# A change to a kernel

A Trainium2 kernel in raw Bass. Each change is traced through the code before it is run; then its result is given, and at the end why.

## The inputs

From the reference program:

~~~python
kernel_name = 'mk_flamingo_gated_d1_seqx_r4_2a2c68'
~~~

The reference program's inputs, by name, type and shape:

~~~text
x: float32 [4, 1024, 256]
ctx_1024: float32 [4, 77, 256]
g_xattn: float32 [1]
g_ffn: float32 [1]
L0_xattn_W_q: float32 [256, 256]
L0_xattn_b_q: float32 [256]
L0_xattn_W_k: float32 [256, 256]
L0_xattn_b_k: float32 [256]
L0_xattn_W_v: float32 [256, 256]
L0_xattn_b_v: float32 [256]
L0_xattn_W_o: float32 [256, 256]
L0_xattn_b_o: float32 [256]
L0_ffn_ln_g: float32 [256]
L0_ffn_ln_b: float32 [256]
L0_ffn_Wr: float32 [256, 7]
L0_ffn_W1: float32 [7, 256, 1024]
L0_ffn_W3: float32 [7, 256, 1024]
L0_ffn_W2: float32 [7, 1024, 256]
L0_ffn_W1s: float32 [256, 1024]
L0_ffn_W3s: float32 [256, 1024]
L0_ffn_W2s: float32 [1024, 256]
~~~

## The kernel

This version passes the check below. Parts that the changes do not touch are left out, as marked.

~~~python
from contextlib import ExitStack
import concourse.bass as bass
import concourse.mybir as mybir
F32 = mybir.dt.float32
F32R = mybir.dt.float32r
I32 = mybir.dt.int32
U32 = mybir.dt.uint32
ALU = mybir.AluOpType
ACT = mybir.ActivationFunctionType
AX = mybir.AxisListType
P = 128
B, S, D = 4, 1024, 256
SK = 77
H, DH = 16, 16
FF = 1024
E = 7
CAP = 732
EPS = 1e-5
T = B * S
N = 512
TT = N // P
NB = T // N
KD = D // P
NF = FF // P
NPAIR = H // 2
NG = 2
SLOT = 2 * DH
RT = 122
NR = CAP // RT
HALF = CAP // 2
NTT = T // P
NSL = E * NR
WCOLS = KD * FF
PIECE = 512
NPIECE = 3 * WCOLS // PIECE
# ... lines 36 to 46 stand in the diff
    def __init__(self, i, c):
        self.i, self.c = i, c
        self.n = i * 2 + c
    def at(self, n):
        return isinstance(self.n, int) and self.n == n
    def next(self):
        return Turn(self.i, 1) if self.c == 0 else Turn(self.i + 1, 0)
    def prev(self):
        return Turn(self.i, 0) if self.c == 1 else Turn(self.i - 1, 1)
def first_period(do, b):
# ... lines 57 to 68 left out
    do("transpose_x", n)
    do("maxima", b, 2)
# ... lines 71 to 76 stand in the diff
        do("scores", b, half)
    do("stack", n)
# ... lines 79 to 84 left out
    do("maxima_T", n)
    do("stack_maxima", n)
# ... lines 87 to 92 stand in the diff
    def nxt(step, *args):
        do(step, n, *args)
    def up(k):
        do("up", f, k)
# ... lines 97 to 109 stand in the diff
    up(2)
    do("project", b)
# ... lines 112 to 119 left out
    up(4)
    down(2)
    do("logits", b)
# ... lines 123 to 128 stand in the diff
    down(4)
    down(5)
    nxt("maxima", 3)
# ... lines 132 to 139 stand in the diff
    down(7)
    do("shared_out", f)
def last_period(do, b):
    f = b.prev()
    def up(n, e=f):
# ... lines 145 to 153 stand in the diff
    do("project", b)
# ... lines 155 to 161 left out
    up(5)
    do("logits", b)
# ... lines 164 to 193 stand in the diff
    def do(step, *args):
        if step in steps:
            steps[step](*args)
# ... lines 197 to 216 left out
    return p % 4 // 2
# ... lines 218 to 227 stand in the diff
    if b.at(1):
# ... lines 229 to 236 left out
class Steps:
    def __init__(self, eng, sem, base):
        self.eng, self.sem, self.base, self.k = eng, sem, base, 0
    def did(self, ins):
        self.k += 1
        ins.then_inc(self.sem, 1)
    def wait(self):
        self.eng.wait_ge(self.sem, self.base + self.k)
def build(nc, a, out):
# ... lines 246 to 248 left out
    def sb(name, shape, dt=F32):
        return ctx.enter_context(nc.sbuf_tensor(name, shape, dt))
    KB = 256
    AR = sb("split_operands", [P, 142 * KB], F32R)
    def ar(off_kb, *dims):
        n = 1
        for d in dims:
            n *= d
        v = AR[:, off_kb * KB:off_kb * KB + n]
        names = "abcd"[:len(dims)]
        if len(dims) == 1:
            return v
        return v.rearrange(f"p ({' '.join(names)}) -> p {' '.join(names)}", **dict(zip(names, dims)))
    W0 = ar(0, 2, 3, WCOLS)
    W1_ = ar(48, 2, 3, WCOLS)
# ... lines 264 to 269 left out
    hTs = [ar(130, 2, KD, N), ar(106, 2, KD, N)]
    gT = ar(114, 2, RING, N)
# ... lines 272 to 274 left out
    wrs = sb("router_split", [P, KD, 2 * E], F32R)
# ... lines 276 to 287 left out
    prob = [af(8, 2, N), af(12, 2, N), af(20, 2, N), sb("probabilities", [P, 2, N])]
# ... lines 289 to 297 left out
    stage = [af(0, WCOLS), af(8, WCOLS)]
    xg = [af(16, NR, D), af(22, NR, D)]
    ye = af(28, NR, D)
    rc = sb("recip_den", [P, N])
# ... lines 302 to 304 left out
    ctx_f = af(36, KD, B, SK)
# ... lines 306 to 313 stand in the diff
    bk = sb("bias_k", [P, KD])
    lng = sb("ln_gain", [P, KD])
    lnb = sb("ln_bias", [P, KD])
# ... lines 317 to 328 left out
    tabg = sb("gather_table", [P, NSL], I32)
    tabs = sb("scatter_table", [P, NSL], I32)
    tabw = sb("gate_table", [P, NSL])
    gidx = [sb("gather_now0", [P, NR], I32), sb("gather_now1", [P, NR], I32)]
    sidx = [sb("scatter_now0", [P, NR], I32), sb("scatter_now1", [P, NR], I32)]
    gw = [sb("gates_now0", [P, NR]), sb("gates_now1", [P, NR])]
# ... lines 335 to 371 stand in the diff
    stage_loaded = [sig["stage_loaded0"], sig["stage_loaded1"]]
    shared_loaded = [sig[f"shared_loaded{j}"] for j in range(3)]
    x_loaded = [sig["x_loaded0"], sig["x_loaded1"]]
    out_stored = [sig["out_stored0"], sig["out_stored1"]]
# ... lines 376 to 387 left out
    def matrix(e, m):
        buf = (e.c + m) % 2
        order = [(0, 0), (0, 2), (1, 1)] if buf == 0 else [(0, 1), (1, 0), (1, 2)]
        before = 16 if buf == 0 else 0
        return buf, (e.i * 3 + order.index((e.c, m)) + 1) * 16 + before
    def q_of(b):
        return hTs[0] if b.at(0) else qT
    def apart(eng):
        eng.sem_inc(sig["passed"], 1)
# ... lines 397 to 511 left out
    def _(pool):
        st = Steps(pool, sig["pool_const"], 0)
        def do(ins):
            st.did(ins)
            st.wait()
# ... lines 517 to 523 left out
        do(pool.affine_select(out=kneg, in_=kneg.bitcast(F32), compare_op=ALU.not_equal, fill=-1.0, base=0,
                              pattern=[[-1, H], [0, SK]], channel_multiplier=1))
# ... lines 526 to 528 left out
        do(pool.affine_select(out=lower[:, :], in_=mones[:, :], compare_op=ALU.is_gt, fill=0.0, base=0,
                              pattern=[[1, P]], channel_multiplier=-1))
# ... lines 531 to 573 left out
        def norm2(b):
            pool.wait_ge(sig["rstd2_ready"], b.n)
            pool.wait_ge(sig["mv2_ready"], b.n + 1)
            apart(pool)
            pool.tensor_scalar(vs[1][:, :], mv[1][:, :, 1], 1.0 + EPS, EPS * EPS, ALU.mult, ALU.add)\
# ... lines 579 to 615 stand in the diff
            for t in range(NR):
                pool.indirect_dma_start(xg[e.c][0:RT, t, :], None, zscr,
# ... lines 618 to 627 stand in the diff
            for half in range(2):
                if half == 1 and has_second_next(e):
                    pool.wait_ge(sig["xeT_ready"], (e.n + 1) * 2 * KD)
                    gather(e.next().next())
                pool.wait_ge(sig["acc_done"], T // P + (e.n * 2 + half + 1) * (NR // 2))
# ... lines 633 to 641 left out
    def _(act):
# ... lines 643 to 705 left out
        def attention_hi(b):
            act.wait_ge(sig["attn_done"], (b.n + 1) * NG)
            act.copy(q_of(b)[:, 0, 1], att[:, 1]).then_inc(sig["ah_ready"], 1)
        def transpose_z(b):
            for k in range(KD):
                act.wait_ge(sig["zT_ready"], b.n * KD + k + 1)
                act.activation(hTs[b.c][:, 0, k], bank[z_bank(b) + k][:, :], ACT.Identity, bias=lnb[:, k:k + 1],
# ... lines 713 to 719 stand in the diff
        def up(b, f):
            if f >= 1:
                hidden_hi(b, f - 1)
            act.wait_ge(sig["a_ready"], b.n * NF + f + 1)
            if f >= 2:
                act.wait_ge(sig["gmul_done"], b.n * NF + f - 1)
            act.activation(sil[f % 2], bank[2 * f % 3][:, :], ACT.Silu).then_inc(sig["sil_done"], 1)
        def last_hidden(b):
            hidden_hi(b, NF - 1)
        def split_piece(e, n):
# ... lines 730 to 734 left out
            act.copy(dst, stage[buf][:, j * PIECE:(j + 1) * PIECE]).then_inc(sig["wsplit_hi"], 1)
        def xe_hi(e, g):
            k, half = g % KD, g // KD
            ps = bank[XE_BANK[g] if e.at(0) else 7]
# ... lines 739 to 768 stand in the diff
            for n in range(2 * NF + 1):
                if n >= 1:
                    act.wait_ge(sig["gmul_done"], base + n)
                    act.copy(gT[:, 0, (n - 1) % RING, 0:HALF], gf[:, (n - 1) % 2, 0:HALF]).then_inc(sig["gh_ready"], 1)
                if n < 2 * NF:
                    act.wait_ge(sig["a_ready"], base + n + 1)
# ... lines 775 to 782 left out
    def _(dve):
# ... lines 784 to 822 left out
            st = Steps(dve, sig["dve_s1"], b.n * 7)
# ... lines 824 to 859 left out
            st = Steps(dve, sig["dve_s2"], b.n * 7)
# ... lines 861 to 877 left out
        def transpose_z(b):
            for k in range(KD):
                dve.wait_ge(sig["hl_ready"], b.n * KD + k)
                dve.wait_ge(sig["hh_ready"], b.n * KD + k + 1)
                dve.tensor_scalar(hf[:, :], bank[z_bank(b) + k][:, :], lng[:, k:k + 1], lnb[:, k:k + 1], ALU.mult, ALU.add)\
                   .then_inc(sig["hf_ready"], 1)
                dve.wait_ge(sig["hf_ready"], b.n * KD + k + 1)
                dve.tensor_tensor(hTs[b.c][:, 1, k], hf[:, :], hTs[b.c][:, 0, k].bitcast(F32), ALU.subtract)\
# ... lines 886 to 893 stand in the diff
               .then_inc(sig["gl_ready"], 1)
        def up(b, f):
            if f >= 1:
                hidden_lo(b, f - 1)
            dve.wait_ge(sig["b_ready"], b.n * NF + f + 1)
            dve.wait_ge(sig["sil_done"], b.n * NF + f + 1)
            if f >= 2:
# ... lines 901 to 906 stand in the diff
            for t in range(TT):
                dve.wait_ge(sig["acc_ready"], b.n * TT + t // 2 * 2 + 2)
# ... lines 909 to 992 stand in the diff
            ps = bank[XE_BANK[g] if e.at(0) else 7]
            dve.wait_ge(sig["xe_lo"], e.n * 4 + g)
            dve.wait_ge(sig["xe_hi"], e.n * 4 + g + 1)
            dve.tensor_scalar(hf[:, 0:HALF], ps[:, 0:HALF], lng[:, k:k + 1], lnb[:, k:k + 1], ALU.mult, ALU.add)\
               .then_inc(sig["xe_f"], 1)
# ... lines 998 to 1010 stand in the diff
            dve.tensor_copy(gw[e.c][0:RT, :], tabw[0:RT, bass.ds(e.n * NR, NR)]).then_inc(sig["gw_ready"], 1)
        def split_piece(e, n):
            m, j = n // 4, n % 4
            buf, _ = matrix(e, m)
            dve.wait_ge(sig["wsplit_hi"], e.n * NPIECE + 4 * NSTEP0 + n + 1)
            w = W1_ if e.c == 0 else W0
            cols = slice(j * PIECE, (j + 1) * PIECE)
            dve.tensor_tensor(w[:, 1, m, cols], stage[buf][:, cols], w[:, 0, m, cols].bitcast(F32), ALU.subtract)\
               .then_inc(sig["wsplit_lo"], 1)
        def y_out(e, half):
# ... lines 1021 to 1026 stand in the diff
                dve.tensor_scalar(ye[0:RT, r, :], bank[4 + t][0:RT, 0:D], gw[e.c][0:RT, r:r + 1], None, ALU.mult)\
                   .then_inc(sig["acc_done"], 1)
        def expert(e):
            base = NB * NF + e.n * 2 * NF
            dve.wait_ge(sig["acc_done"], T // P + e.n * NR)
# ... lines 1032 to 1035 left out
            for n in range(2 * NF + 1):
# ... lines 1037 to 1041 left out
                if n < 2 * NF:
# ... lines 1043 to 1045 left out
                    dve.tensor_tensor(gf[:, n % 2, 0:HALF], bank[2 * (n % 2) + 1][:, 0:HALF], sil[n % 2][:, 0:HALF],
                                      ALU.mult).then_inc(sig["gmul_done"], 1)
                if not e.at(E - 1) and n < NPIECE:
                    split_piece(e.next(), n)
                if not e.at(E - 1) and n in XT_AT:
                    xe_lo(e.next(), XT_AT.index(n))
# ... lines 1052 to 1059 stand in the diff
        def three(o, lhs, rhs, first, last):
            pe.matmul(o, lhs[0], rhs[0], start=first, stop=False)
# ... lines 1062 to 1135 left out
        def maxima_T(b):
            pe.wait_ge(sig["m_done"], (b.n + 1) * TT)
            for t in range(TT):
                mm = pe.transpose(bank[maxT_bank(b)][0:H, t * P:(t + 1) * P], mx[:, t], ident[:, :])
            mm.then_inc(sig["mT_ready"], 1)
        def pv(b, p):
            half = p // 4
            if p == 0:
                if b.at(0):
# ... lines 1145 to 1153 stand in the diff
            s = place_in_tile(p)
            for values in (True, False):
                for q in (p, p + 1):
                    for w in range(2):
                        at = column_tile(q, w)
                        mm = pe.matmul(bank[4 + 2 * half + (0 if values else 1)][at:at + SLOT, :],
# ... lines 1160 to 1177 left out
        def scores(b, half):
# ... lines 1179 to 1190 left out
            else:
# ... lines 1192 to 1199 stand in the diff
                    pe.wait_ge(sig["x1_ready"], b.n * TT + t - banks + 1)
                for k in range(KD):
                    mm = three(bank[project_bank(b, t)][:, 0:D], [q_of(b)[:, j, k, t * P:(t + 1) * P] for j in range(2)],
                               [wat[:, j, 3, k] for j in range(2)], k == 0, k == KD - 1)
                mm.then_inc(sig["oproj_ready"], 1)
        def transpose_z(b):
# ... lines 1206 to 1209 left out
            for k in range(KD):
                for t in range(TT):
                    if k == 0:
                        pe.wait_ge(sig["z_ready"], b.n * TT + t + 1)
                    mm = pe.transpose(bank[z_bank(b) + k][:, t * P:(t + 1) * P], zb[:, t, k * P:(k + 1) * P], ident[:, :])
                mm.then_inc(sig["zT_ready"], 1)
        def logits(b):
            if b.at(0):
                pe.wait_ge(sig["wr_ready"], 1)
# ... lines 1219 to 1232 stand in the diff
                pe.wait_ge(sig["wsplit_lo"], 4 * NSTEP0)
            for w, ready in ((0, sig["a_ready"]), (1, sig["b_ready"])):
                if w == 0 and f >= 2:
                    pe.wait_ge(sig["gmul_done"], b.n * NF + f - 1)
                if w == 1 and f >= 1:
                    pe.wait_ge(sig["sil_done"], b.n * NF + f)
                for k in range(KD):
                    mm = three(bank[(2 * f + w) % 3][:, :],
                               [W0[:, j, w, k * FF + f * P:k * FF + (f + 1) * P] for j in range(2)],
                               [hTs[b.c][:, j, k] for j in range(2)], k == 0, k == KD - 1)
                mm.then_inc(ready, 1)
        def down(b, f):
            pe.wait_ge(sig["gl_ready"], b.n * NF + f + 1)
            for t in range(TT):
# ... lines 1247 to 1250 left out
                pe.matmul(o, lhs[0], rhs[1], start=False, stop=False, skip_group_check=True)
# ... lines 1252 to 1283 stand in the diff
                          "logits_T": logits_T, "up": up, "down": down, "count": count, "place": place,
                          "first_tokens": first_tokens})
        def expert(e):
            base = NB * NF + e.n * 2 * NF
            w = W1_ if e.c == 0 else W0
            def down(n):
                half, f = n // NF, n % NF
# ... lines 1291 to 1344 left out
~~~

## The check

Each version is built for the chip and then run in the instruction-level simulator with its race detector on. The run must end, and the outputs must be finite and agree with the reference within bounds. A version can fail by a data race, a semaphore race, a deadlock, NaN or inf, wrong values, a read of memory that it has not written, or a refusal by the build. The simulator fills memory that was never written with NaN and refuses most reads of bytes that still belong to an earlier tile.

## Change 1, to the kernel above

~~~diff
--- before.py
+++ after.py
@@ -36,11 +36,13 @@
 RING = 4
 NCONST = 8
 NQST = 13
-XE_BANK = (1, 3, 4, 5)
+XE_BANK = (3, 4, 5, 3)
 XT_AT = (6, 8, 10, 12)
-OHB = 4
-OHV = 8
-TABLE_AT = 4
+NCHOOSE = 15
+NSLOTS = 10
+NASSIGN = 2 * TT
+NVAL = 3 * NSL
+POOL_PIECES = 8
 NSTEP0 = WCOLS // PIECE
 MAX_HEADS = ((0, 6), (6, 12), (12, 16))
 class Turn:
@@ -71,6 +73,7 @@
     do("maxima", b, 3)
     do("maxima_T", b)
     do("stack_maxima", b)
+    do("route_const")
     do("queries", n)
     do("first_scores", b)
     for half in range(2):
@@ -87,6 +90,9 @@
     do("norm2", b)
     do("transpose_z", b)
     do("first_scores", n)
+    do("logits", b)
+    do("logits_T", b)
+    do("choose", b)
     do("norm", n.next())
 def period(do, b):
     n, f = b.next(), b.prev()
@@ -97,13 +103,16 @@
     def down(k):
         do("down", f, k)
     nxt("keys")
+    if not b.at(1):
+        do("slots", f)
     do("scores", b, 0)
+    if b.at(1):
+        do("count", f)
+        do("counted", f)
+        do("slots", f)
     do("scores", b, 1)
-    if b.at(1):
-        do("logits", f)
     up(0)
-    if b.at(1):
-        do("logits_T", f)
+    do("place", f)
     do("attention_hi", b)
     up(1)
     nxt("transpose_x")
@@ -123,6 +132,7 @@
     up(5)
     do("logits_T", b)
     down(3)
+    do("choose", b)
     nxt("maxima", 1)
     up(6)
     nxt("maxima", 2)
@@ -132,8 +142,10 @@
     up(7)
     nxt("maxima_T")
     nxt("stack_maxima")
+    do("count", b)
     down(6)
     do("last_hidden", f)
+    do("counted", b)
     nxt("first_scores")
     if not b.at(NB - 2):
         do("norm", n.next())
@@ -145,9 +157,11 @@
         do("up", e, n)
     def down(n, e=f):
         do("down", e, n)
+    do("slots", f)
     do("scores", b, 0)
     do("scores", b, 1)
     up(0)
+    do("place", f)
     up(1)
     do("attention_hi", b)
     up(2)
@@ -164,30 +178,32 @@
     down(3)
     up(6)
     do("logits_T", b)
-    do("choose", 0)
+    do("choose", b)
+    do("first_pieces", 0)
     down(4)
     down(5)
     up(7)
+    do("count", b)
+    do("counted", b)
     down(6)
     do("last_hidden", f)
-    do("choose", 1)
+    do("slots", b)
+    do("first_pieces", 1)
     down(7)
     do("shared_out", f)
-    for k in range(NF):
+    up(0, b)
+    do("place", b)
+    do("table")
+    do("first_pieces", 2)
+    for k in range(1, NF):
         up(k, b)
-        if k == 0:
-            do("count")
-        if k == 1:
-            do("slots")
-        do("place", k, 0)
+        if k == NF - 1:
+            do("first_tokens", 0)
         if k >= 2:
             down(k - 2, b)
-        do("place", k, 1)
-        if k == TABLE_AT:
-            do("table")
     do("last_hidden", b)
-    do("first_tokens")
     down(NF - 2, b)
+    do("first_tokens", 1)
     down(NF - 1, b)
     do("shared_out", b)
 def token_blocks(eng, steps):
@@ -218,10 +234,10 @@
 def feature_at(h):
     p, w = h // 2, h % 2
     return h // 8 * P + column_tile(p, w) + place_in_tile(p) * DH
-def placed(k, part):
-    each = -(-2 * NTT // (2 * (TABLE_AT - 2)))
-    m = 2 * (k - 3) + part
-    return min(max(m, 0) * each, 2 * NTT), min(max(m + 1, 0) * each, 2 * NTT)
+def count_bank(b):
+    return 7 if b.at(0) else 4
+def place_bank(b):
+    return 5 if b.at(NB - 1) else 3
 def max_banks(b, t):
     if b.at(0):
         return (0, 1, 2) if t % 2 else (3, 4, 5)
@@ -306,8 +322,7 @@
     ident = sb("ident", [P, P])
     mones = sb("ones", [P, P])
     lower = sb("earlier_tokens", [P, P])
-    lgall = sb("logit_parts", [P, NTT, 2 * E])
-    lgs = sb("logits_T", [2 * E, N])
+    lgs = prob[3][0:2 * E, 0]
     tbo = af(19, D)
     bvb = af(39, D)[0:SK]
     bq = sb("bias_q", [P, KD])
@@ -335,37 +350,39 @@
     bank = [ctx.enter_context(nc.psum_tensor(f"bank{j}", [P, 512], F32)) for j in range(8)]
     kscr = nc.dram_tensor("k_scratch", (2, D, B * SK), F32).ap()
     zscr = nc.dram_tensor("z_scratch", (T, D), F32).ap()
-    at = {}
-    def rt(region_kb, *dims):
-        n = 1
-        for d in dims:
-            n *= d
-        off = at.get(region_kb, 0)
-        at[region_kb] = off + n
-        v = AF[:, region_kb * KB + off:region_kb * KB + off + n]
-        names = "abcd"[:len(dims)]
-        if len(dims) == 1:
-            return v
-        return v.rearrange(f"p ({' '.join(names)}) -> p {' '.join(names)}", **dict(zip(names, dims)))
-    r_lg, r_tmp, r_em8 = (rt(16, NTT, E) for _ in range(3))
-    r_oh = rt(16, 2, NTT, E)
-    r_tot, r_inc = (rt(16, 2 * NTT, E) for _ in range(2))
-    r_m, r_i, r_g = (rt(24, 2, NTT) for _ in range(3))
-    r_d, r_e2, r_tok = (rt(24, NTT) for _ in range(3))
-    r_pos, r_hi, r_lo, r_ge, r_ones = (rt(24, 2 * NTT) for _ in range(5))
-    r_iota = rt(24, P)
-    r_steps = rt(24, NR)
-    r_row = rc[:, 0:OHB * RT].rearrange("p (a b) -> p a b", a=OHB)
-    r_val = [rt(36, OHV, 2, NSL), rt(44, OHV, 2, NSL)]
-    assert at[16] <= 8 * KB and at[24] <= 4 * KB and at[36] <= 4 * KB
+    r_lg, r_tmp = sb("logits", [P, TT, E]), sb("route_tmp", [P, TT, E])
+    r_em8 = sb("expert_minus_8", [P, E])
+    r_oh = sb("one_hots", [P, 2, TT, E])
+    r_cum = [sb("counts_before0", [P, 2, TT, E]), sb("counts_before1", [P, 2, TT, E])]
+    r_m, r_i = sb("top_values", [P, 2, TT]), sb("top_experts", [P, 2, TT])
+    r_d, r_e2 = sb("top_difference", [P, TT]), sb("top_ratio", [P, TT])
+    r_g, r_gl = sb("gates", [P, 2, TT]), sb("gates_lo", [P, 2, TT])
+    r_gh = sb("gates_hi", [P, 2, TT], F32R)
+    r_tok = sb("token_numbers", [P, 2, TT])
+    r_inc = sb("positions_by_expert", [P, NASSIGN, E])
+    r_reach = sb("steps_reached", [P, NASSIGN, NR - 1])
+    r_pos, r_ge, r_hi, r_lo = (sb(f"slot_{n}", [P, NASSIGN]) for n in ("position", "steps", "column", "row"))
+    r_iota = sb("row_numbers", [P, P])
+    r_steps = sb("step_bounds", [P, NR - 1])
+    r_slot = sb("slot_numbers", [P, NR])
+    r_mask = sb("second_choices", [P, E, NR])
+    r_tab = sb("table_parts", [P, 2, 3, NSL])
+    def one_hot_rows(b):
+        return ar(96, NASSIGN, RT) if b.at(NB - 1) else \
+            gT[:, 0, 2:4].rearrange("p a n -> p (a n)")[:, 0:NASSIGN * RT].rearrange("p (n r) -> p n r", n=NASSIGN)
+    def one_hot_values(b):
+        return ar(100, 2, TT, 3, NSL) if b.at(NB - 1) else \
+            gT[:, 1, 2:4].rearrange("p a n -> p (a n)")[:, 0:NASSIGN * NVAL]\
+            .rearrange("p (c t k s) -> p c t k s", c=2, t=TT, k=3)
     names = """passed consts_loaded bk_loaded ctx_loaded wk_loaded wq_loaded wo_loaded stage_loaded0 stage_loaded1 shared_loaded0 shared_loaded1 shared_loaded2 x_loaded0 x_loaded1 ident_ready zeros_ready ones_ready pool_const
     tanh_done wsplit_hi wsplit_lo tbo_ready ctx_hi ctx_lo wr_hi wr_ready kps_ready k_hi k_lo k_stored vps_ready v_ready
     mv_ready rstd_pre rstd_ready xn_ready xb_ready xT_ready xh_ready xl_ready q_ready qh_ready ql_ready
     qst_loaded qst_rest_loaded kst_loaded kbd_loaded vst_ready m_ready m_done mT_ready mtr_ready
     scores_ready exp_done pv_done recip_done attn_done ah_ready al_ready oproj_ready x1_ready mv2_ready rstd2_pre rstd2_ready
-    z_ready z_stored zT_ready hh_ready hf_ready hl_ready lg_ready lgs_ready lgT_ready lg_done
+    z_ready z_stored zT_ready hh_ready hf_ready hl_ready lg_ready lgs_ready lgT_ready lg_low lg_done
     a_ready b_ready sil_done gmul_done gh_ready gl_ready acc_ready acc_done out_stored0 out_stored1
-    dve_s1 dve_s2 route_step r_onehots r_counts slots_ready rexp_done r_const tab_done oh_row oh_column oh_val oh_used
+    dve_s1 dve_s2 choose_step slot_step table_step r_onehots r_counts counts_read r_totals rexp_done gates_ready r_const
+    oh_row oh_column gate_parts oh_val placed place_added tok_next
     gather_idx gathered0 gathered1 scattered ye_free
     xeT_ready xe_hi xe_f xe_lo sidx_ready gw_ready""".split()
     sig = {n: sem(n) for n in names}
@@ -579,37 +596,49 @@
                 .then_inc(sig["rstd2_pre"], 1)
             pool.wait_ge(sig["rstd2_pre"], b.n + 1)
             pool.tensor_tensor(rstd[1][:, :], vs[1][:, :], nhalf[:, :], ALU.pow).then_inc(sig["rstd2_ready"], 1)
-        def route_const(ch):
-            if ch > 0:
-                return
-            pool.wait_ge(sig["lg_done"], NB)
-            pool.wait_ge(sig["z_stored"], 16 * NB)
-            pool.iota(r_em8, pattern=[[0, NTT], [1, E]], base=-8, channel_multiplier=0,
+        def route_const():
+            for c in range(2):
+                pool.memset(r_cum[c][:, :, :, :], 0.0).then_inc(sig["r_const"], 1)
+            pool.memset(r_tab[:, :, :, :], 0.0).then_inc(sig["r_const"], 1)
+            pool.iota(r_em8[:, :], pattern=[[1, E]], base=-8, channel_multiplier=0,
                       allow_small_or_imprecise_dtypes=True).then_inc(sig["r_const"], 1)
-            pool.iota(r_tok, pattern=[[P, NTT]], base=1, channel_multiplier=1,
+            pool.iota(r_tok[:, :, :], pattern=[[0, 2], [P, TT]], base=1, channel_multiplier=1,
                       allow_small_or_imprecise_dtypes=True).then_inc(sig["r_const"], 1)
-            pool.iota(r_iota, pattern=[[1, P]], base=0, channel_multiplier=0,
+            pool.iota(r_iota[:, :], pattern=[[1, P]], base=0, channel_multiplier=0,
                       allow_small_or_imprecise_dtypes=True).then_inc(sig["r_const"], 1)
-            pool.iota(r_steps, pattern=[[RT, NR]], base=RT, channel_multiplier=0,
+            pool.iota(r_steps[:, :], pattern=[[RT, NR - 1]], base=RT, channel_multiplier=0,
                       allow_small_or_imprecise_dtypes=True).then_inc(sig["r_const"], 1)
-            pool.memset(r_ones, 1.0).then_inc(sig["r_const"], 1)
-            for n in range(NPIECE):
+            pool.iota(r_slot[:, :], pattern=[[RT, NR]], base=0, channel_multiplier=1,
+                      allow_small_or_imprecise_dtypes=True).then_inc(sig["r_const"], 1)
+        def split_pieces(part):
+            for n in range(part * 4, min(part * 4 + 4, POOL_PIECES)):
                 m, j = n // 4, n % 4
                 cols = slice(j * PIECE, (j + 1) * PIECE)
                 pool.wait_ge(sig["wsplit_hi"], 4 * NSTEP0 + n + 1)
                 pool.tensor_tensor(W1_[:, 1, m, cols], stage[matrix(Turn(0, 0), m)[0]][:, cols],
                                    W1_[:, 0, m, cols].bitcast(F32), ALU.subtract).then_inc(sig["wsplit_lo"], 1)
-        def onehot_values():
-            pool.wait_ge(sig["slots_ready"], 1)
-            gall = r_g.rearrange("p c t -> p (c t)")
-            wide = lambda v: v.unsqueeze(2).broadcast_to([P, OHV, NSL])
-            for n in range(0, 2 * NTT, OHV):
-                v = r_val[n // OHV % 2]
-                pool.wait_ge(sig["oh_column"], n // OHV + 1)
-                pool.tensor_tensor(v[:, :, 0], v[:, :, 1], wide(r_tok[:, n % NTT:n % NTT + OHV]), ALU.mult)\
-                    .then_inc(sig["oh_val"], 1)
-                pool.wait_ge(sig["oh_val"], n // OHV * 2 + 1)
-                pool.tensor_tensor(v[:, :, 1], v[:, :, 1], wide(gall[:, n:n + OHV]), ALU.mult).then_inc(sig["oh_val"], 1)
+        def onehot_values(b):
+            wide = lambda v: v.unsqueeze(3).broadcast_to([P, 2, TT, NSL])
+            v = one_hot_values(b)
+            pool.wait_ge(sig["oh_column"], b.n + 1)
+            if b.at(0):
+                pool.wait_ge(sig["r_const"], 8)
+            pool.wait_ge(sig["tok_next"], b.n)
+            pool.tensor_tensor(v[:, :, :, 0], v[:, :, :, 2].bitcast(F32), wide(r_tok[:, :, :]), ALU.mult)\
+                .then_inc(sig["oh_val"], 1)
+            pool.wait_ge(sig["gates_ready"], b.n + 1)
+            apart(pool)
+            pool.tensor_scalar(r_gh[:, :, :], r_g[:, :, :], 1.0, None, ALU.mult).then_inc(sig["gate_parts"], 1)
+            pool.wait_ge(sig["gate_parts"], b.n * 2 + 1)
+            pool.tensor_tensor(r_gl[:, :, :], r_g[:, :, :], r_gh[:, :, :].bitcast(F32), ALU.subtract)\
+                .then_inc(sig["gate_parts"], 1)
+            pool.tensor_tensor(v[:, :, :, 1], v[:, :, :, 2].bitcast(F32), wide(r_gh[:, :, :].bitcast(F32)), ALU.mult)\
+                .then_inc(sig["oh_val"], 1)
+            pool.wait_ge(sig["gate_parts"], b.n * 2 + 2)
+            pool.wait_ge(sig["oh_val"], b.n * 3 + 2)
+            pool.tensor_tensor(v[:, :, :, 2], v[:, :, :, 2].bitcast(F32), wide(r_gl[:, :, :]), ALU.mult)\
+                .then_inc(sig["oh_val"], 1)
+            pool.tensor_scalar(r_tok[:, :, :], r_tok[:, :, :], float(N), None, ALU.add).then_inc(sig["tok_next"], 1)
         def gather(e):
             pool.wait_ge(sig["gather_idx"], e.n + 1)
             apart(pool)
@@ -618,10 +647,12 @@
                                         bass.IndirectOffsetOnAxis(ap=gidx[e.c][0:RT, t:t + 1].bitcast(U32), axis=0))\
                     .then_inc(gathered[e.c], 16)
         def first_gather():
+            pool.wait_ge(sig["z_stored"], 16 * NB)
             gather(Turn(0, 0))
             gather(Turn(0, 1))
         token_blocks(pool, {"norm": norm, "scores": attention_lo, "stack": stationary_values, "norm2": norm2,
-                            "choose": route_const, "slots": onehot_values, "table": first_gather})
+                            "route_const": route_const, "first_pieces": split_pieces, "slots": onehot_values,
+                            "table": first_gather})
         for c in range(2):
             pool.wait_ge(out_stored[c], 16 * NB // 2 + 16 * c)
         def expert(e):
@@ -713,7 +744,7 @@
                                scale=lng[:, k:k + 1]).then_inc(sig["hh_ready"], 1)
         def logits(b):
             act.wait_ge(sig["lg_ready"], b.n + 1)
-            act.copy(lgs[:, :], bank[3 if b.at(0) else 5][0:2 * E, :]).then_inc(sig["lgs_ready"], 1)
+            act.copy(lgs, bank[4 if b.at(0) else 5][0:2 * E, :]).then_inc(sig["lgs_ready"], 1)
         def hidden_hi(b, f):
             act.wait_ge(sig["gmul_done"], b.n * NF + f + 1)
             act.copy(gT[:, 0, f % RING], gf[:, f % 2]).then_inc(sig["gh_ready"], 1)
@@ -739,30 +770,25 @@
             act.wait_ge(sig["xeT_ready"], e.n * 4 + g + 1)
             act.activation(xe[e.c][:, 0, k, half * HALF:(half + 1) * HALF], ps[:, 0:HALF], ACT.Identity,
                            bias=lnb[:, k:k + 1], scale=lng[:, k:k + 1]).then_inc(sig["xe_hi"], 1)
-        def first_pieces(k):
-            for n in range(3 * k, 3 * k + 3):
+        def first_pieces(part):
+            for n in range(4 * part, 4 * part + 4):
                 split_piece(Turn(0, 0), n)
-        def choose(ch):
-            first_pieces(ch)
-        def count():
-            act.wait_ge(sig["r_onehots"], 1)
-            act.activation(r_e2, r_d, ACT.Exp).then_inc(sig["rexp_done"], 1)
-            first_pieces(2)
-        def place(k, part):
-            if k == 1 and part == 0:
-                first_pieces(3)
+        def gate_exps(b):
+            act.wait_ge(sig["r_onehots"], b.n + 1)
+            act.wait_ge(sig["gates_ready"], b.n)
+            act.activation(r_e2[:, :], r_d[:, :], ACT.Exp).then_inc(sig["rexp_done"], 1)
         def store_last(b):
             if b.at(NB - 1):
                 act.wait_ge(sig["acc_done"], NB * TT)
                 act.dma_start(out_rows[b.n], x1[b.c]).then_inc(out_stored[b.c], 16)
-        def first_tokens():
-            for g in range(4):
+        def first_tokens(half):
+            for g in range(2 * half, 2 * half + 2):
                 xe_hi(Turn(0, 0), g)
         token_blocks(act, {"project_keys": project_keys, "project_values": project_values,
                            "first_scores": first_scores, "scores": scores, "attention_hi": attention_hi,
                            "transpose_x": transpose_x, "queries": queries, "maxima_T": maxima_T,
                            "transpose_z": transpose_z, "logits": logits, "up": up, "last_hidden": last_hidden,
-                           "choose": choose, "count": count, "place": place,
+                           "slots": gate_exps, "first_pieces": first_pieces,
                            "first_tokens": first_tokens, "shared_out": store_last})
         def expert(e):
             base = NB * NF + e.n * 2 * NF
@@ -886,8 +912,11 @@
                    .then_inc(sig["hl_ready"], 1)
         def logits_T(b):
             dve.wait_ge(sig["lgT_ready"], b.n + 1)
-            dve.tensor_copy(lgall[:, bass.ds(b.n * TT, TT), :],
-                            bank[3][:, 0:64].rearrange("p (t e) -> p t e", t=TT)[:, :, 0:2 * E]).then_inc(sig["lg_done"], 1)
+            dve.wait_ge(sig["r_onehots"], b.n)
+            parts = bank[5 if b.at(0) else 3][:, 0:64].rearrange("p (t e) -> p t e", t=TT)
+            dve.tensor_copy(r_tmp[:, :, :], parts[:, :, E:2 * E]).then_inc(sig["lg_low"], 1)
+            dve.wait_ge(sig["lg_low"], b.n + 1)
+            dve.tensor_tensor(r_lg[:, :, :], parts[:, :, 0:E], r_tmp[:, :, :], ALU.add).then_inc(sig["lg_done"], 1)
         def hidden_lo(b, f):
             dve.wait_ge(sig["gh_ready"], b.n * NF + f + 1)
             dve.tensor_tensor(gT[:, 1, f % RING], gf[:, f % 2], gT[:, 0, f % RING].bitcast(F32), ALU.subtract)\
@@ -901,6 +930,7 @@
                 dve.wait_ge(sig["gl_ready"], b.n * NF + f - 1)
             dve.tensor_tensor(gf[:, f % 2], bank[(2 * f + 1) % 3][:, :], sil[f % 2], ALU.mult)\
                .then_inc(sig["gmul_done"], 1)
+            last_pieces(b, f)
         def last_hidden(b):
             hidden_lo(b, NF - 1)
         def shared_out(b):
@@ -909,84 +939,92 @@
                 dve.scalar_tensor_tensor(out=x1[b.c][:, t], in0=bank[6 + t // 2][:, t % 2 * D:t % 2 * D + D],
                                          scalar=tgf[:, 0:1], in1=x1[b.c][:, t], op0=ALU.mult, op1=ALU.add)\
                    .then_inc(sig["acc_done"], 1)
-        rst = Steps(dve, sig["route_step"], 0)
-        def do(ins):
-            rst.did(ins)
-            rst.wait()
-        def choose(ch):
+        def choose(b):
+            st = Steps(dve, sig["choose_step"], b.n * NCHOOSE)
+            def do(ins):
+                st.did(ins)
+                st.wait()
             fl = lambda v: v.rearrange("p t e -> p (t e)")
-            bc = lambda v: v.unsqueeze(2).broadcast_to([P, NTT, E])
-            if ch == 0:
-                dve.wait_ge(sig["lg_done"], NB)
-                dve.wait_ge(sig["r_const"], 5)
-                do(dve.tensor_tensor(r_lg, lgall[:, :, 0:E], lgall[:, :, E:2 * E], ALU.add))
-            else:
-                do(dve.scalar_tensor_tensor(out=fl(r_lg), in0=fl(r_oh[:, 0]), scalar=-3e38, in1=fl(r_lg),
+            bc = lambda v: v.unsqueeze(2).broadcast_to([P, TT, E])
+            em8 = r_em8[:, :].unsqueeze(1).broadcast_to([P, TT, E])
+            if b.at(0):
+                dve.wait_ge(sig["r_const"], 8)
+            dve.wait_ge(sig["lg_done"], b.n + 1)
+            dve.wait_ge(sig["r_counts"], b.n)
+            dve.wait_ge(sig["rexp_done"], b.n)
+            for c in range(2):
+                if c == 1:
+                    do(dve.scalar_tensor_tensor(out=fl(r_lg[:, :, :]), in0=fl(r_oh[:, 0]), scalar=-3e38,
+                                                in1=fl(r_lg[:, :, :]), op0=ALU.mult, op1=ALU.add))
+                do(dve.tensor_reduce(r_m[:, c], r_lg[:, :, :], AX.X, ALU.max))
+                do(dve.tensor_tensor(r_tmp[:, :, :], r_lg[:, :, :], bc(r_m[:, c]), ALU.is_equal))
+                do(dve.tensor_tensor(r_tmp[:, :, :], r_tmp[:, :, :], em8, ALU.mult))
+                do(dve.tensor_reduce(r_i[:, c], r_tmp[:, :, :], AX.X, ALU.min))
+                do(dve.tensor_tensor(r_oh[:, c], em8, bc(r_i[:, c]), ALU.is_equal))
+            st.did(dve.tensor_tensor(r_d[:, :], r_m[:, 1], r_m[:, 0], ALU.subtract))
+            now, after = r_cum[b.c], r_cum[1 - b.c]
+            for t in range(TT - 1):
+                do(dve.tensor_tensor(now[:, :, t + 1], now[:, :, t], r_oh[:, :, t], ALU.add))
+            assert st.k == NCHOOSE
+            dve.tensor_tensor(after[:, :, 0], now[:, :, TT - 1], r_oh[:, :, TT - 1], ALU.add).then_inc(sig["r_onehots"], 1)
+        def counted(b):
+            dve.wait_ge(sig["r_counts"], b.n + 1)
+            dve.tensor_tensor(r_inc[:, :, :], bank[count_bank(b)][:, 0:NASSIGN * E].rearrange("p (n e) -> p n e", e=E),
+                              r_oh.rearrange("p c t e -> p (c t) e"), ALU.mult).then_inc(sig["counts_read"], 1)
+        def slots(b):
+            st = Steps(dve, sig["slot_step"], b.n * NSLOTS)
+            def do(ins):
+                st.did(ins)
+                st.wait()
+            cols, rows = one_hot_values(b), one_hot_rows(b)
+            wide = lambda v, n: v.unsqueeze(2).broadcast_to([P, NASSIGN, n])
+            each = lambda v, n: v.unsqueeze(1).broadcast_to([P, NASSIGN, n])
+            dve.wait_ge(sig["counts_read"], b.n + 1)
+            do(dve.tensor_reduce(r_pos[:, :], r_inc[:, :, :], AX.X, ALU.add))
+            do(dve.tensor_scalar(r_pos[:, TT:], r_pos[:, TT:], -1.0, float(CAP - 1), ALU.mult, ALU.add))
+            do(dve.tensor_tensor(r_reach[:, :, :], wide(r_pos[:, :], NR - 1), each(r_steps[:, :], NR - 1), ALU.is_ge))
+            do(dve.tensor_reduce(r_ge[:, :], r_reach[:, :, :], AX.X, ALU.add))
+            do(dve.scalar_tensor_tensor(out=r_hi[:, :], in0=r_i.rearrange("p c t -> p (c t)"), scalar=float(NR),
+                                        in1=r_ge[:, :], op0=ALU.mult, op1=ALU.add))
+            do(dve.tensor_scalar(r_hi[:, :], r_hi[:, :], 8.0 * NR, None, ALU.add))
+            st.did(dve.scalar_tensor_tensor(out=r_lo[:, :], in0=r_ge[:, :], scalar=-float(RT), in1=r_pos[:, :],
                                             op0=ALU.mult, op1=ALU.add))
-            do(dve.tensor_reduce(r_m[:, ch], r_lg, AX.X, ALU.max))
-            do(dve.tensor_tensor(r_tmp, r_lg, bc(r_m[:, ch]), ALU.is_equal))
-            do(dve.tensor_tensor(r_tmp, r_tmp, r_em8, ALU.mult))
-            do(dve.tensor_reduce(r_i[:, ch], r_tmp, AX.X, ALU.min))
-            do(dve.tensor_tensor(r_oh[:, ch], r_em8, bc(r_i[:, ch]), ALU.is_equal))
-            if ch == 1:
-                dve.tensor_tensor(r_d, r_m[:, 1], r_m[:, 0], ALU.subtract).then_inc(sig["r_onehots"], 1)
-        def count():
-            dve.wait_ge(sig["rexp_done"], 1)
-            do(dve.tensor_scalar(r_d, r_e2, 1.0, None, ALU.add))
-            do(dve.reciprocal(r_g[:, 0], r_d))
+            dve.tensor_tensor(cols[:, :, :, 2].rearrange("p c t s -> p (c t) s"), each(r_iota[:, 0:NSL], NSL),
+                              wide(r_hi[:, :], NSL), ALU.is_equal).then_inc(sig["oh_column"], 1)
+            dve.wait_ge(sig["rexp_done"], b.n + 1)
+            dve.wait_ge(sig["gate_parts"], b.n * 2)
+            dve.wait_ge(sig["oh_val"], b.n * 3)
+            do(dve.tensor_scalar(r_g[:, 1], r_e2[:, :], 1.0, None, ALU.add))
+            do(dve.reciprocal(r_g[:, 0], r_g[:, 1]))
             do(dve.tensor_scalar(r_g[:, 0], r_g[:, 0], tgf[:, 0:1], None, ALU.mult))
-            do(dve.tensor_tensor(r_g[:, 1], r_g[:, 0], r_e2, ALU.mult))
-            dve.wait_ge(sig["r_counts"], 2)
-            do(dve.tensor_copy(r_tot, bank[4][:, 0:2 * NTT * E].rearrange("p (t e) -> p t e", e=E)))
-            for e in range(E):
-                rst.did(dve.tensor_tensor_scan(r_inc[:, :, e], r_ones, r_tot[:, :, e], 0.0, ALU.mult, ALU.add))
-            rst.wait()
-            do(dve.tensor_tensor(r_inc, r_inc, r_tot, ALU.subtract))
-            do(dve.tensor_tensor(r_inc, bank[3][:, 0:2 * NTT * E].rearrange("p (t e) -> p t e", e=E), r_inc, ALU.add))
-            do(dve.tensor_tensor(r_inc, r_inc, r_oh.rearrange("p c t e -> p (c t) e"), ALU.mult))
-            do(dve.tensor_reduce(r_pos, r_inc, AX.X, ALU.add))
-        def onehot_columns(m):
-            n = m * OHV
-            if n >= 2 * OHV:
-                dve.wait_ge(sig["oh_used"], n - OHV)
-            dve.tensor_tensor(r_val[m % 2][:, :, 1], r_iota[:, 0:NSL].unsqueeze(1).broadcast_to([P, OHV, NSL]),
-                              r_hi[:, n:n + OHV].unsqueeze(2).broadcast_to([P, OHV, NSL]), ALU.is_equal)\
-               .then_inc(sig["oh_column"], 1)
-        def slots():
-            reached = r_inc.rearrange("p t e -> p (t e)")[:, 0:2 * NTT * NR].rearrange("p (t k) -> p t k", k=NR)
-            do(dve.tensor_tensor(reached, r_pos.unsqueeze(2).broadcast_to([P, 2 * NTT, NR]),
-                                 r_steps.unsqueeze(1).broadcast_to([P, 2 * NTT, NR]), ALU.is_ge))
-            do(dve.tensor_reduce(r_ge, reached, AX.X, ALU.add))
-            do(dve.tensor_scalar(r_hi, r_i.rearrange("p c t -> p (c t)"), float(NR), 8.0 * NR, ALU.mult, ALU.add))
-            do(dve.tensor_tensor(r_hi, r_hi, r_ge, ALU.add))
-            do(dve.scalar_tensor_tensor(out=r_lo, in0=r_ge, scalar=-float(RT), in1=r_pos, op0=ALU.mult, op1=ALU.add))
-            do(dve.tensor_scalar(r_ge, r_pos, float(CAP), None, ALU.is_ge))
-            last = dve.scalar_tensor_tensor(out=r_lo, in0=r_ge, scalar=1e6, in1=r_lo, op0=ALU.mult, op1=ALU.add)
-            last.then_inc(sig["slots_ready"], 1)
-            dve.wait_ge(sig["slots_ready"], 1)
-            onehot_columns(0)
-            onehot_columns(1)
-        def onehot_rows(first, last):
-            for n in range(first, last):
-                if n >= OHV and n % OHV == OHB and n + OHB < 2 * NTT:
-                    onehot_columns(n // OHV + 1)
-                if n >= OHB:
-                    dve.wait_ge(sig["oh_used"], n - OHB + 1)
-                dve.tensor_scalar(r_row[:, n % OHB], r_iota[:, 0:RT], r_lo[:, n:n + 1], None, ALU.is_equal)\
-                   .then_inc(sig["oh_row"], 1)
-        def place(k, part):
-            onehot_rows(*placed(k, part))
+            dve.tensor_tensor(r_g[:, 1], r_g[:, 0], r_e2[:, :], ALU.mult).then_inc(sig["gates_ready"], 1)
+            assert st.k == NSLOTS
+            dve.tensor_tensor(rows, each(r_iota[:, 0:RT], RT), wide(r_lo[:, :], RT), ALU.is_equal)\
+               .then_inc(sig["oh_row"], 1)
+        def place(b):
+            dve.wait_ge(sig["placed"], b.n + 1)
+            dve.wait_ge(sig["place_added"], b.n)
+            tab = r_tab[0:RT].rearrange("p c k s -> p (c k s)")
+            dve.tensor_tensor(tab, bank[place_bank(b)][0:RT, 0:2 * NVAL], tab, ALU.add).then_inc(sig["place_added"], 1)
         def table():
-            dve.wait_ge(sig["oh_used"], 2 * NTT)
-            tk = r_val[0][:, 0, 0]
-            do(dve.tensor_copy(tabw[0:RT, :], bank[5][0:RT, NSL:2 * NSL]))
-            do(dve.tensor_scalar(tk[0:RT], bank[5][0:RT, 0:NSL], -1.0, None, ALU.add))
-            do(dve.tensor_scalar(tabg[0:RT, :], tk[0:RT], 0.0, None, ALU.max))
-            do(dve.tensor_scalar(r_val[0][0:RT, 0, 1], tk[0:RT], 0.0, 2.0 * T, ALU.is_lt, ALU.mult))
-            dve.tensor_tensor(tabs[0:RT, :], tk[0:RT], r_val[0][0:RT, 0, 1], ALU.add).then_inc(sig["tab_done"], 1)
-            dve.wait_ge(sig["tab_done"], 1)
+            st = Steps(dve, sig["table_step"], 0)
+            def do(ins):
+                st.did(ins)
+                st.wait()
+            dve.wait_ge(sig["r_totals"], 1)
+            do(dve.tensor_tensor(r_mask[0:RT], r_slot[0:RT].unsqueeze(1).broadcast_to([RT, E, NR]),
+                                 bank[3][0:RT, 0:E].unsqueeze(2).broadcast_to([RT, E, NR]), ALU.is_ge))
+            dve.wait_ge(sig["place_added"], NB)
+            second = r_mask[0:RT].rearrange("p e r -> p (e r)").unsqueeze(1).broadcast_to([RT, 3, NSL])
+            do(dve.tensor_tensor(r_tab[0:RT, 1], r_tab[0:RT, 1], second, ALU.mult))
+            do(dve.tensor_tensor(r_tab[0:RT, 0], r_tab[0:RT, 0], r_tab[0:RT, 1], ALU.add))
+            do(dve.tensor_scalar(r_tab[0:RT, 1, 0], r_tab[0:RT, 0, 0], -1.0, None, ALU.add))
+            do(dve.tensor_scalar(tabg[0:RT, :], r_tab[0:RT, 1, 0], 0.0, None, ALU.max))
             for c in range(2):
                 dve.tensor_copy(gidx[c][0:RT, :], tabg[0:RT, c * NR:(c + 1) * NR]).then_inc(sig["gather_idx"], 1)
+            do(dve.tensor_tensor(tabw[0:RT, :], r_tab[0:RT, 0, 1], r_tab[0:RT, 0, 2], ALU.add))
+            do(dve.tensor_scalar(r_tab[0:RT, 1, 1], r_tab[0:RT, 1, 0], 0.0, 2.0 * T, ALU.is_lt, ALU.mult))
+            do(dve.tensor_tensor(tabs[0:RT, :], r_tab[0:RT, 1, 0], r_tab[0:RT, 1, 1], ALU.add))
         def xe_lo(e, g):
             k, half = g % KD, g // KD
             cols = slice(half * HALF, (half + 1) * HALF)
@@ -998,13 +1036,22 @@
             dve.wait_ge(sig["xe_f"], e.n * 4 + g + 1)
             dve.tensor_tensor(xe[e.c][:, 1, k, cols], hf[:, 0:HALF], xe[e.c][:, 0, k, cols].bitcast(F32), ALU.subtract)\
                .then_inc(sig["xe_lo"], 1)
-        def first_tokens():
-            for g in range(4):
+        def first_tokens(half):
+            for g in range(2 * half, 2 * half + 2):
                 xe_lo(Turn(0, 0), g)
+        def last_pieces(b, f):
+            if b.at(NB - 1) and 1 <= f <= NPIECE - POOL_PIECES:
+                n = POOL_PIECES + f - 1
+                m, j = n // 4, n % 4
+                cols = slice(j * PIECE, (j + 1) * PIECE)
+                dve.wait_ge(sig["wsplit_lo"], 4 * NSTEP0 + n)
+                dve.wait_ge(sig["wsplit_hi"], 4 * NSTEP0 + n + 1)
+                dve.tensor_tensor(W1_[:, 1, m, cols], stage[matrix(Turn(0, 0), m)[0]][:, cols],
+                                  W1_[:, 0, m, cols].bitcast(F32), ALU.subtract).then_inc(sig["wsplit_lo"], 1)
         token_blocks(dve, {"project_keys": project_keys, "keys_lo": keys_lo, "project_values": project_values, "norm": norm, "scores": scores, "transpose_x": transpose_x, "project": project,
                            "queries": queries, "norm2": norm2, "transpose_z": transpose_z, "logits_T": logits_T,
                            "maxima": maxima, "up": up, "last_hidden": last_hidden, "shared_out": shared_out,
-                           "choose": choose, "count": count,
+                           "choose": choose, "counted": counted,
                            "slots": slots, "place": place, "table": table, "first_tokens": first_tokens})
         def index_now(e):
             dve.tensor_copy(sidx[e.c][0:RT, :], tabs[0:RT, bass.ds(e.n * NR, NR)]).then_inc(sig["sidx_ready"], 1)
@@ -1021,6 +1068,8 @@
             if half == 0:
                 dve.wait_ge(sig["gw_ready"], e.n + 1)
                 dve.wait_ge(sig["ye_free"], e.n + 1)
+                for c in range(2):
+                    dve.wait_ge(out_stored[c], 16 * NB // 2 + 16 * c)
             for t in range(NR // 2):
                 dve.wait_ge(sig["acc_ready"], T // P + (e.n * 2 + half) * (NR // 2) + t + 1)
                 r = half * (NR // 2) + t
@@ -1052,8 +1101,6 @@
                 if n == NF + 1:
                     y_out(e, 0)
             y_out(e, 1)
-        for c in range(2):
-            dve.wait_ge(out_stored[c], 16 * NB // 2 + 16 * c)
         with_experts(dve, expert)
     @block.tensor
     def _(pe):
@@ -1145,9 +1192,14 @@
                     pe.wait_ge(sig["ones_ready"], 1)
                     pe.wait_ge(sig["ql_ready"], 2 * KD)
                 pe.wait_ge(sig["vst_ready"], (b.i + 1) * 4)
+                if b.at(1):
+                    pe.wait_ge(sig["lg_done"], 1)
+                elif not b.at(0):
+                    pe.wait_ge(sig["counts_read"], b.n)
             if p == 4:
                 if b.at(1):
                     pe.wait_ge(sig["hl_ready"], KD)
+                    pe.wait_ge(sig["counts_read"], 1)
                 elif not b.at(0):
                     pe.wait_ge(sig["acc_done"], (b.n - 1) * TT)
             pe.wait_ge(sig["exp_done"], b.n * NPAIR + p + 2)
@@ -1192,8 +1244,7 @@
                 pv(b, NPAIR - 2)
         def project(b):
             pe.wait_ge(sig["al_ready"], (b.n + 1) * KD)
-            if b.at(1):
-                pe.wait_ge(sig["lg_done"], 1)
+            pe.wait_ge(sig["place_added"], b.n)
             for t in range(TT):
                 banks = 2 if b.at(0) else 3
                 if t >= banks:
@@ -1219,14 +1270,15 @@
             pe.wait_ge(sig["hl_ready"], (b.n + 1) * KD)
             for k in range(KD):
                 for j in range(2):
-                    mm = pe.matmul(bank[3 if b.at(0) else 5][0:2 * E, :], wrs[:, k, :], hTs[b.c][:, j, k], start=(k + j == 0),
+                    mm = pe.matmul(bank[4 if b.at(0) else 5][0:2 * E, :], wrs[:, k, :], hTs[b.c][:, j, k], start=(k + j == 0),
                                    stop=(k + j == 2))
             mm.then_inc(sig["lg_ready"], 1)
         def logits_T(b):
             pe.wait_ge(sig["lgs_ready"], b.n + 1)
             apart(pe)
             for t in range(TT):
-                mm = pe.transpose(bank[3][:, 16 * t:16 * t + 2 * E], lgs[:, t * P:(t + 1) * P], ident[0:2 * E, 0:2 * E])
+                mm = pe.transpose(bank[5 if b.at(0) else 3][:, 16 * t:16 * t + 2 * E], lgs[:, t * P:(t + 1) * P],
+                                  ident[0:2 * E, 0:2 * E])
             mm.then_inc(sig["lgT_ready"], 1)
         def up(b, f):
             if b.at(0) and f == 0:
@@ -1252,32 +1304,40 @@
                 mm = pe.matmul(o, lhs[1], rhs[0], start=False, stop=(f == NF - 1), skip_group_check=True)
                 if f == NF - 1:
                     mm.then_inc(sig["acc_ready"], 1)
-        def count():
-            pe.wait_ge(sig["r_onehots"], 1)
-            oh = r_oh.rearrange("p c t e -> p (c t e)")
-            pe.matmul(bank[3][:, 0:2 * NTT * E], lower[:, :], oh, start=True, stop=True).then_inc(sig["r_counts"], 1)
-            pe.matmul(bank[4][:, 0:2 * NTT * E], mones[:, :], oh, start=True, stop=True).then_inc(sig["r_counts"], 1)
-        def place(k, part):
-            for n in range(*placed(k, part)):
-                pe.wait_ge(sig["oh_row"], n + 1)
-                pe.wait_ge(sig["oh_val"], 2 * (n // OHV + 1))
-                mm = pe.matmul(bank[5][0:RT, 0:2 * NSL], r_row[:, n % OHB],
-                               r_val[n // OHV % 2][:, n % OHV].rearrange("p a b -> p (a b)"),
-                               start=(n == 0), stop=(n == 2 * NTT - 1))
-                mm.then_inc(sig["oh_used"], 1)
+        def count(b):
+            pe.wait_ge(sig["r_onehots"], b.n + 1)
+            o = bank[count_bank(b)][:, 0:NASSIGN * E]
+            pe.matmul(o, lower[:, :], r_oh.rearrange("p c t e -> p (c t e)"), start=True, stop=False)
+            pe.matmul(o, mones[:, :], r_cum[b.c].rearrange("p c t e -> p (c t e)"), start=False, stop=True)\
+              .then_inc(sig["r_counts"], 1)
+            if b.at(NB - 1):
+                pe.matmul(bank[3][:, 0:E], mones[:, :], r_cum[1 - b.c][:, 0, 0], start=True, stop=True)\
+                  .then_inc(sig["r_totals"], 1)
+        def place(b):
+            pe.wait_ge(sig["oh_row"], b.n + 1)
+            pe.wait_ge(sig["oh_val"], 3 * (b.n + 1))
+            rows, vals = one_hot_rows(b), one_hot_values(b)
+            for c in range(2):
+                for t in range(TT):
+                    mm = pe.matmul(bank[place_bank(b)][0:RT, c * NVAL:(c + 1) * NVAL], rows[:, c * TT + t],
+                                   vals[:, c, t].rearrange("p k s -> p (k s)"), start=(t == 0), stop=(t == TT - 1))
+            mm.then_inc(sig["placed"], 1)
         def xpose(e, g):
             k, half = g % KD, g // KD
             pe.wait_ge(gathered[e.c], (e.i + 1) * NR * 16)
             if not e.at(0):
                 pe.wait_ge(sig["xe_lo"], e.n * 4 + g)
+            elif g == 0:
+                pe.wait_ge(sig["place_added"], NB)
+            elif g == 3:
+                pe.wait_ge(sig["xe_lo"], 1)
             ps = bank[XE_BANK[g] if e.at(0) else 7]
             for t in range(NR // 2):
                 mm = pe.transpose(ps[:, t * RT:(t + 1) * RT], xg[e.c][0:RT, half * (NR // 2) + t, k * P:(k + 1) * P],
                                   ident[0:RT, 0:RT])
             mm.then_inc(sig["xeT_ready"], 1)
-        def first_tokens():
-            pe.wait_ge(sig["gmul_done"], NB * NF - 1)
-            for g in range(4):
+        def first_tokens(half):
+            for g in range(2 * half, 2 * half + 2):
                 xpose(Turn(0, 0), g)
         token_blocks(pe, {"project_keys": project_keys, "project_values": project_values, "transpose_x": transpose_x, "queries": queries, "maxima": maxima, "maxima_T": maxima_T,
                           "first_scores": first_scores, "scores": scores, "project": project, "transpose_z": transpose_z, "logits": logits,
~~~

### Trace

1. The hunks in order.
- Constants: `XE_BANK` becomes (3,4,5,3). New are NCHOOSE 15, NSLOTS 10, NASSIGN 8, NVAL 126 and POOL_PIECES 8.
- Schedules: routing moves from the end into each block, as `choose`, `count`, `counted`, `slots`, `place`.
- Buffers: `lgs` becomes a view of `prob[3]`. `r_*` become small tensors. One-hots live in `gT` ring slots 2 and 3, or at `ar(96)` and `ar(100)` for block 7.
- Pool: constants, pieces 0-7, and `onehot_values` per block.
- ACT: `logits` copies from bank 4 for block 0; `gate_exps`.
- DVE: `logits_T`, `choose`, `counted`, `slots`, `place`, `table`, `last_pieces`; the `out_stored` waits move into `y_out`.
- PE: new waits in `pv`, `project` and `xpose`; per-block `count` and `place`.

2. Counts. In `choose`, c=0 gives 5 steps, c=1 gives 6, `r_d` 1 and the loop 3, making 15. In `slots`, six `do`, one `did` and three `do` make 10. `r_const` receives 2+1+5 = 8, which matches `wait_ge(sig["r_const"], 8)`. Both asserts hold.

3. Shapes. `rows` holds 8·122 = 976 floats and `vals` 8·126 = 1008, both within the 1024 of two ring slots. For block 7 they take 3904 and 4032 bytes, so `ar(96)` ends below `ar(100)`, which ends below 104 KB. `place` writes 252 columns of one bank. SBUF loses `lgall` (1792 B) and `lgs` (2048 B) and gains roughly 3.2 KB, so the space does not grow.

4. Is the arithmetic the same routing? `r_i` holds i−8, so `r_hi` = 6(i−8)+ge+48 = 6i+ge. A first choice at pos 732 has ge 5 and row 122, which matches no row in 0..121. A second choice takes 731−pos. It is kept only where slot ≥ the first-choice total, which is pos ≤ 731−total, equal to total+pos < 732. A negative position has ge 0 and a negative row, hence no match. The dropped set agrees, and an empty slot gives token −1, gather 0 and scatter 8191, as before.

5. Running counts. Block 0 reads `r_cum[0]`, with column 0 zeroed, and writes `after` into `r_cum[1]` column 0; block 1 swaps. `count` adds lower·one-hot to ones·before. May `choose(b)` overwrite what PE reads? `dve.wait_ge(sig["r_counts"], b.n)` holds it until the previous count has finished. The totals matmul reads `r_cum[0][:,0,0]` after block 7, which is final.

6. PSUM accumulation in `place`. Group c=0 ends at t=3 before c=1 starts in the same bank. The second start clears bits, not data, as the Trainium skill's PSUM page states, and nothing adds to the first group afterwards.

7. `gT` reuse, block b=2, f=1. `slots(1)` writes ring slots 2 and 3, last read by `down(0, 7)`. DVE's earlier `shared_out(0)` waited for all its `acc_ready`, so those reads are over. After `place(1)`, ACT writes slot 2 in `up(3)` once `gmul_done` reaches 1·8+3. That multiply follows DVE's `dve.wait_ge(sig["placed"], b.n + 1)` in program order. The overwrite is ordered behind PE's reads. The Pool writes are covered by `oh_val` 3(b+1) before PE reads them.

8. Pool's gate chain. DVE rewrites `r_g` after `gate_parts` ≥ 2b and `oh_val` ≥ 3b, so block b−1's readers are finished. `r_gl` is written after `gate_parts` 2b+1 and read after 2b+2. The in-place multiply of column 2 waits for `oh_val` 3b+2, so both readers have landed. `r_tok` advances after that same wait, and the next block waits on `tok_next`.

9. Banks for block 0. Logits use 4, transposes 5, counts 7. `pv(1, 0)` waits for `lg_done` 1, which covers 4 and 5; `pv(1, 4)` waits for `counts_read` 1, which covers 7. Does `count(0)` hit a live `z_bank`? It follows `r_onehots`, hence `lg_done` and `hl_ready`, so those reads have ended.

10. Middle blocks. `count(b)` in bank 4 follows PE's `maxima_T`, which waits for every `m_done`; the next `pv(b+1, 0)` waits for `counts_read` b+1. `place(f)` in bank 3 is protected by `project`'s `place_added` ≥ b.n. Could `transpose_x`, between them, use bank 3? Formerly `logits_T(0)` held bank 3 over that interval with its guard at `project` too. Its bank line is left out.

11. `lgs` inside `prob[3]`. PE's `logits_T` precedes the next scores in PE order, and ACT's exp waits on those scores, so the view is read before it is overwritten. `first_scores(1)` runs before `logits(0)`; which probability buffers it fills is in left-out lines. `pv` at p=0 asks for only two exps.

12. First expert tokens. g=0 in bank 3 waits for `place_added` 8, which precedes DVE's mask read of that bank. However `xpose` also waits for `gathered`, which follows `gather_idx`, issued after the mask step completed. g=3 reuses bank 3 after `xe_lo` 1, which itself follows `xe_hi` 1, so both readers of g=0 are past.

13. Pieces. Pool raises `wsplit_lo` to 16+8 = 24. DVE at f=1 waits 24 and raises 25; f=4 waits 27 and raises 28. Pool's part 2 is an empty range. The two incrementing engines are ordered.

14. Deadlock. In block 1 PE issues `count(0)` before the `pv` at p=4, and `count(0)` needs only the finished `choose(0)`. In the last block, PE's `first_tokens(0)` waits on gathers fed by DVE's `table`, which precedes DVE's `up(1)`. Nothing waits backwards.

15. Moved waits. `z_stored` now stands before the first gather. `out_stored` stands before the first `ye` write; what else it guarded is not printed. Operands are legal: one PSUM input per DVE instruction, and none on Pool. Token numbers up to 4096 need 12 significant bits in F32R and gates are split in two; the Trainium skill does not give F32R's width.

16. No printed line gives a fault. The riskiest access is the one-hots in `gT`, closed by `placed` ahead of `gmul_done`. What remains is overlap of `ar(96)` or early `gT` with unprinted views. A pass is forecast.

Verdict before the run: it passes the check (chance of passing: 73 in 100).

### Result

The version failed with a data race.

~~~text
PsumBankConflict: PSUM bank conflict (core 0): PE WRITE(bank3) and the earlier DVE READ(bank3) both use PSUM bank 3, partitions 0-31, and nothing orders them: the earlier instruction is DVE instruction #870 and engine PE is only synchronized with DVE instructions through #867.
Prior Instruction I-4055 : DVE TensorScalarPtr wait:S[xe_hi]>=4 out=[dt.float32@recip_den_set:[[512, 128], [1, 366]]] in=[dt.float32@bank3_set:[[512, 128], [1, 366]], dt.float32@ln_gain_set+1:[[2, 128], [1, 1]], dt.float32@ln_bias_set+1:[[2, 128], [1, 1]]] op0=AluOpType.mult reverse0=False op1=AluOpType.add reverse1=False apply_transpose=False is_tensor_scalar_addr=False is_scalar_tensor_tensor=False is_tensor_tensor_scan=False negate_second_output=False  update:S[xe_f]++1
Current Instruction I-7707 :  PE Matmult out=[dt.float32@bank3_set:[[512, 128], [1, 366]]] in=[dt.float32r@split_operands_set+33280:[[36352, 128], [1, 366]], dt.float32r@split_operands_set+14464:[[36352, 128], [1, 128]]] start_tensor_calc=True stop_tensor_calc=False tile_size=(128, 128) tile_position=(0, 0) 
~~~

## Trying a fix

The earlier access, DVE #870, is `xe_lo` for g=3: it waits for `xe_hi` 4 and reads 366 columns of bank 3. The current one is PE's first `W1_` matmul of expert 0: offset 14464 is 48·256 + 2048 + 128, so m=1, f=1. PE has seen DVE through #867, which is `xe_lo` 2; g=2 and g=3 take two instructions each after it. The changed `XE_BANK = (3, 4, 5, 3)` set this off: formerly g=3 used bank 5. A repair must keep second-half tokens out of bank 3. Bank 4 serves: it is free once g=1 is read, at `xe_lo` 2, and the old version held g=2 there. A longer wait before the expert would delay all its matmuls. Banks 4 and 5 then hold g=2 and g=3, as before.

~~~diff
--- before.py
+++ after.py
@@ -37,5 +37,5 @@
 NCONST = 8
 NQST = 13
-XE_BANK = (3, 4, 5, 3)
+XE_BANK = (3, 4, 5, 4)
 XT_AT = (6, 8, 10, 12)
 NCHOOSE = 15
@@ -1331,5 +1331,5 @@
                 pe.wait_ge(sig["place_added"], NB)
             elif g == 3:
-                pe.wait_ge(sig["xe_lo"], 1)
+                pe.wait_ge(sig["xe_lo"], 2)
             ps = bank[XE_BANK[g] if e.at(0) else 7]
             for t in range(NR // 2):
~~~

Bank 3 now holds only g=0, which `xe_lo` 2 covers. The g=3 transposes in bank 4 wait for both readers of g=1, since `xe_lo` 2 follows `xe_hi` 2. That wait needs only `first_tokens(0)`, so no cycle arises. Bank 4 is next written by the expert's down products, likely after `gl_ready`, which follows DVE's token work. The remaining risk is a later fault in left-out expert lines, such as the moved `out_stored` waits. Chance of passing: 84 in 100.

The patched version passed the check.

The run confirms the patch under the check, not on a chip. It cures the fault. "A repair must keep second-half tokens out of bank 3" is too strong: a PE wait for `xe_lo` 4 after the transposes in `first_tokens(1)` would also order it, as would one just before n=1. "first `W1_` matmul" is wrong too, as n=0 comes earlier. "#867, which is `xe_lo` 2" is wrong: `last_hidden(b)` stands between the two halves of `first_tokens`, so #867 is its `gl_ready` subtraction, which PE's last `down` waited for, and `xe_lo` 2 comes one instruction before. Given up: g=3's transposes may no longer overlap g=1's readers.

## Why change 1 failed

The deciding rule is the message's: PE may write a PSUM bank only after it is synchronized with the earlier DVE reader of that bank in the same partitions. The first token half needs only g=0 and g=1. PE's waits in `expert` are left out, but the message shows that none before this write covered g=3's reader. Before the change, g=3's bank 5 kept them apart.

On a chip, when the two overlap, the Trainium skill's PSUM page gives `PSUM_COLLISION`, with wrong data read.

The trace in hindsight. Step 12 is true as far as it goes, but it stops short. It says "g=3 reuses bank 3 after `xe_lo` 1 ... so both readers of g=0 are past". That closes what came before g=3 in bank 3, but it never asks who writes bank 3 after g=3. Step 16's "No printed line gives a fault" is the false step, and the forecast rests on it.

The next user was printed. DVE's `expert` multiplies `bank[2 * (n % 2) + 1][:, 0:HALF]`, so PE must fill bank 3 at n=1. PE's `half, f = n // NF, n % NF` puts n=1 in the first token half, while `half = g // KD` puts g=3 in the second. The old `XE_BANK` (1, 3, 4, 5) fits that: first-half pieces took the product banks 1 and 3, and second-half pieces took 4 and 5, which `y_out` reads later as `bank[4 + t]`. The edit broke that pairing. The patched version again gives both second-half pieces banks 4 and 5, in the other order.

Recounted, the totals of steps 2, 4 and 13 hold.

To carry over. When a change moves a piece of staging data to another PSUM bank, check the bank's next writer as well as its last reader: find the wait that puts that write after the moved piece's readers, especially where the next phase starts on only half of the data.
